# A change to a kernel

A Trainium2 kernel in Tile for eight cores. Each change is traced through the code before it is run; then its result is given, and at the end why.

## The reference

~~~python
import numpy as np
import jax
import jax.numpy as jnp
def _softmax(x, axis=-1):
    return jax.nn.softmax(x, axis=axis)
def _gelu(x):
    return jax.nn.gelu(x, approximate=True)
def _silu(x):
    return jax.nn.silu(x)
def _sigmoid(x):
    return jax.nn.sigmoid(x)
def _layernorm(x, axis=-1, eps=1e-05):
    m = jnp.mean(x, axis=axis, keepdims=True)
    v = jnp.var(x, axis=axis, keepdims=True)
    return (x - m) / jnp.sqrt(v + eps)
def _scatter_add(tgt, idx, src, axis=0):
    return tgt.at[idx].add(src)
def _segment_sum(src, seg, n):
    return jax.ops.segment_sum(src, seg, n)
kernel_name = 'mk_seq_preln_d1_jaxref_r4_2909f6'
def setup_float32(seed: int=0):
    np.random.seed(seed)
    _w = jnp.asarray
    def _L0_attn_setup():
        import jax, jax.numpy as jnp
        import numpy as np
        B, S, D, H = (2, 512, 256, 16)
        HD = D // H
        key = jax.random.key(0)
        k0, k1, k2 = jax.random.split(key, 3)
        return {'x': jax.random.normal(k0, (B, S, D), jnp.float32), 'qkv_w': jax.random.normal(k1, (D, 3 * D), jnp.float32) / np.sqrt(D).astype(np.float32), 'qkv_b': jnp.zeros((3 * D,), jnp.float32), 'out_w': jax.random.normal(k2, (D, D), jnp.float32) / np.sqrt(D).astype(np.float32), 'out_b': jnp.zeros((D,), jnp.float32)}
    _L0_attn_in = _L0_attn_setup()
    def _L0_ffn_setup():
        import jax, jax.numpy as jnp
        import numpy as np
        B, L, D = (2, 256, 256)
        HID, E, K = (512, 8, 2)
        key = jax.random.key(0)
        ks = jax.random.split(key, 4)
        std = 0.02
        return {'x': jax.random.normal(ks[0], (B, L, D), dtype=jnp.float32), 'router_scale': jnp.ones((D,), dtype=jnp.float32), 'router_w': jax.random.normal(ks[1], (D, E), dtype=jnp.float32) * std, 'gating_w': jax.random.normal(ks[2], (E, 2, HID, D), dtype=jnp.float32) * std, 'linear_w': jax.random.normal(ks[3], (E, HID, D), dtype=jnp.float32) * std, 'per_expert_scale': jnp.ones((E,), dtype=jnp.float32)}
    _L0_ffn_in = _L0_ffn_setup()
    _d = {'L0_attn_x': _L0_attn_in['x'], 'L0_attn_qkv_w': _L0_attn_in['qkv_w'], 'L0_attn_qkv_b': _L0_attn_in['qkv_b'], 'L0_attn_out_w': _L0_attn_in['out_w'], 'L0_attn_out_b': _L0_attn_in['out_b'], 'L0_ffn_router_scale': _L0_ffn_in['router_scale'], 'L0_ffn_router_w': _L0_ffn_in['router_w'], 'L0_ffn_gating_w': _L0_ffn_in['gating_w'], 'L0_ffn_linear_w': _L0_ffn_in['linear_w'], 'L0_ffn_per_expert_scale': _L0_ffn_in['per_expert_scale']}
    _x0 = _d['L0_attn_x']
    _d['L0_attn_x'] = jax.random.normal(jax.random.fold_in(jax.random.key(0), 1), (8, 1024, 256), dtype=_x0.dtype)
    del _x0
    return _d
def reference_float32(L0_attn_x, L0_attn_qkv_w, L0_attn_qkv_b, L0_attn_out_w, L0_attn_out_b, L0_ffn_router_scale, L0_ffn_router_w, L0_ffn_gating_w, L0_ffn_linear_w, L0_ffn_per_expert_scale):
    def _L0_attn_ref(x, qkv_w, qkv_b, out_w, out_b):
        import jax, jax.numpy as jnp
        import numpy as np
        B, S, D, H = (2, 512, 256, 16)
        HD = D // H
        b, s, d = x.shape
        h, hd = (H, d // H)
        scale = 1.0 / np.sqrt(hd).astype(np.float32)
        qkv = (x @ qkv_w + qkv_b).reshape(b, s, 3, h, hd)
        q, k, v = (qkv[:, :, 0], qkv[:, :, 1], qkv[:, :, 2])
        logits = jnp.einsum('bqhd,bkhd->bhqk', q, k)
        causal_mask = jnp.triu(jnp.ones((s, s), bool), 1)
        logits = jnp.where(causal_mask, -jnp.inf, logits) * scale
        att = jax.nn.softmax(logits, axis=-1)
        out = jnp.einsum('bhqk,bkhd->bqhd', att, v).reshape(b, s, d)
        return out @ out_w + out_b
    def _L0_ffn_ref(x, router_scale, router_w, gating_w, linear_w, per_expert_scale):
        import jax, jax.numpy as jnp
        import numpy as np
        B, L, D = (2, 256, 256)
        HID, E, K = (512, 8, 2)
        d = x.shape[-1]
        var = jnp.mean(jnp.square(x), axis=-1, keepdims=True)
        r_in = x * jax.lax.rsqrt(var + 1e-06)
        r_in = r_in * jax.lax.rsqrt(jnp.array(d, dtype=r_in.dtype)) * router_scale
        logits = jnp.dot(r_in, router_w).astype(jnp.float32)
        probs = jax.nn.softmax(logits, axis=-1)
        _, top_k_idx = jax.lax.top_k(logits, K)
        indicator = jax.nn.one_hot(top_k_idx, probs.shape[-1], dtype=probs.dtype)
        gate_weights = indicator.sum(axis=-2) * probs
        renorm = jnp.sum(gate_weights, axis=-1, keepdims=True)
        renorm = jnp.where(renorm > 0.0, renorm, 1.0)
        weights = probs / renorm
        top_k_w = jnp.take_along_axis(weights, top_k_idx, axis=-1)
        combine = jnp.einsum('blke,blk->ble', indicator, top_k_w)
        combine = combine * per_expert_scale
        gate0 = jnp.einsum('bld,ehd->bleh', x, gating_w[:, 0])
        gate1 = jnp.einsum('bld,ehd->bleh', x, gating_w[:, 1])
        act = jax.nn.gelu(gate0) * gate1
        out = jnp.einsum('bleh,ehd,ble->bld', act, linear_w, combine)
        return out.astype(x.dtype)
    x = L0_attn_x
    x = x + _L0_attn_ref(_layernorm(x, axis=-1), L0_attn_qkv_w, L0_attn_qkv_b, L0_attn_out_w, L0_attn_out_b)
    x = x + _L0_ffn_ref(_layernorm(x, axis=-1), L0_ffn_router_scale, L0_ffn_router_w, L0_ffn_gating_w, L0_ffn_linear_w, L0_ffn_per_expert_scale)
    return x
_drawn_inputs = setup_float32
def setup_float32(seed=0):
    import zlib
    import numpy as np
    out = dict(_drawn_inputs(seed))
    spreads = {'L0_attn_qkv_b': (0.0, 0.1),
     'L0_attn_out_b': (0.0, 0.1),
     'L0_ffn_router_scale': (1.0, 0.6),
     'L0_ffn_per_expert_scale': (1.0, 0.6)}
    factors = {'L0_ffn_router_w': 3.619, 'L0_ffn_gating_w': 3.128, 'L0_ffn_linear_w': 3.125}
    for name, (base, spread) in spreads.items():
        noise = np.random.default_rng([zlib.crc32(name.encode()), seed]).standard_normal(out[name].shape)
        drawn = base * np.exp(spread * noise) if base else spread * noise
        out[name] = jnp.asarray(drawn.astype(out[name].dtype))
    for name, factor in factors.items():
        out[name] = (out[name] * factor).astype(out[name].dtype)
    return out
def setup_inputs():
    return {k: jnp.asarray(v).astype(jnp.bfloat16) for k, v in setup_float32(0).items()}
def reference(**inputs):
    out = reference_float32(**{k: v.astype(jnp.float32) for k, v in inputs.items()})
    return jax.tree.map(lambda v: v.astype(jnp.bfloat16), out)
~~~

## The kernel

This version passes the check below.

~~~python
import concourse.bass as bass
import concourse.tile as tile
from concourse import mybir
BF = mybir.dt.bfloat16
HF = mybir.dt.float16
F32 = mybir.dt.float32
I32 = mybir.dt.int32
U32 = mybir.dt.uint32
ALU = mybir.AluOpType
ACT = mybir.ActivationFunctionType
ET = mybir.EngineType
NT = 1024
D = 256
H = 16
HD = 16
E = 8
HID = 512
CH = 256
NCH = NT // CH
C = 128
def input_shard_spec():
    return {"L0_attn_x": (("core_a", "core_b", "hbm"), None, None)}
def bcast(ap, n):
    return ap.unsqueeze(len(ap.shape)).to_broadcast(list(ap.shape) + [n])
class K:
    def __init__(self, tc, ins, outs):
        self.tc, self.nc, self.ins, self.outs = tc, tc.nc, ins, outs
    def run(self):
        tc = self.tc
        with (
            tc.sbuf_pool(name="const", bufs=1) as self.cp,
            tc.sbuf_pool(name="work", bufs=2) as self.wp,
            tc.psum_pool(name="ps", bufs=3) as self.ps,
            tc.psum_pool(name="pm", bufs=2) as self.pm,
        ):
            self.setup()
            self.load_x()
            self.load_w()
            for t in range(NCH):
                self.qkv(t)
            for t in range(NCH):
                self.attn(t)
                self.post(t)
                if t > 0:
                    self.moe(t - 1)
                    self.send(t - 1)
            self.moe(NCH - 1)
            self.send(NCH - 1)
    def t(self, pool, shape, dt, name, **kw):
        return pool.tile(shape, dt, name=name, tag=kw.pop("tag", name), **kw)
    def setup(self):
        nc, cp = self.nc, self.cp
        self.ident = self.t(cp, [128, 128], HF, "ident")
        nc.gpsimd.memset(self.ident[:], 1.0)
        nc.gpsimd.affine_select(out=self.ident[:], in_=self.ident[:], compare_op=ALU.is_equal, fill=0.0,
                                base=0, pattern=[[-1, 128]], channel_multiplier=1)
        self.ident32 = self.t(cp, [128, 128], F32, "ident32")
        nc.vector.tensor_copy(self.ident32[:], self.ident[:])
        self.tri = self.t(cp, [128, 128], BF, "tri")
        nc.gpsimd.memset(self.tri[:], 1.0)
        nc.gpsimd.affine_select(out=self.tri[:], in_=self.tri[:], compare_op=ALU.is_gt, fill=0.0,
                                base=0, pattern=[[1, 128]], channel_multiplier=-1)
        self.ones = self.t(cp, [128, 128], BF, "ones")
        nc.vector.memset(self.ones[:], 1.0)
        self.mhalf = self.t(cp, [128, 8], F32, "mhalf")
        nc.vector.memset(self.mhalf[:], -0.5)
        pid_i = self.t(cp, [128, 1], I32, "pid_i")
        nc.gpsimd.iota(pid_i[:], pattern=[[0, 1]], base=0, channel_multiplier=1)
        pid_b = self.t(cp, [128, 1], I32, "pid_b")
        nc.vector.tensor_scalar(pid_b[:], pid_i[:], 16, None, op0=ALU.bitwise_and)
        self.par = self.t(cp, [128, 2], F32, "par")
        nc.vector.tensor_scalar(self.par[:, 0:1], pid_b[:], 0, None, op0=ALU.is_equal)
        nc.vector.tensor_scalar(self.par[:, 1:2], pid_b[:], 16, None, op0=ALU.is_equal)
        io_i = self.t(cp, [128, 8], I32, "io_i")
        nc.gpsimd.iota(io_i[:], pattern=[[1, 8]], base=0, channel_multiplier=0)
        self.iota8 = self.t(cp, [128, 8], F32, "iota8")
        nc.vector.tensor_copy(self.iota8[:], io_i[:])
        self.ebase = self.t(cp, [128, 8], F32, "ebase")
        nc.vector.tensor_scalar(self.ebase[:], self.iota8[:], float(C), None, op0=ALU.mult)
    def load_x(self):
        nc, cp = self.nc, self.cp
        x = self.ins["L0_attn_x"]
        self.x = []
        for t in range(NCH):
            xt = self.t(cp, [128, 2, D], BF, f"x{t}")
            nc.sync.dma_start(out=xt[:], in_=x[0, t * CH:(t + 1) * CH, :].rearrange("(j p) d -> p j d", p=128))
            self.x.append(xt)
    def load_w(self):
        nc, cp, ins = self.nc, self.cp, self.ins
        self.wqkv = self.t(cp, [128, 2, 768], BF, "wqkv")
        nc.scalar.dma_start(out=self.wqkv[:], in_=ins["L0_attn_qkv_w"].rearrange("(k p) n -> p k n", p=128))
        qb = self.t(cp, [128, 6], BF, "qb")
        nc.scalar.dma_start(out=qb[:], in_=ins["L0_attn_qkv_b"].rearrange("(c p) -> p c", p=128), allow_slow_non_contiguous=True)
        self.qb = self.t(cp, [128, 6], F32, "qb32")
        nc.vector.tensor_copy(self.qb[:], qb[:])
        self.kbm = self.t(cp, [128, 2, 2], F32, "kbm")
        for p in range(2):
            for g in range(2):
                nc.vector.tensor_mul(self.kbm[:, p, g:g + 1], self.qb[:, 2 + g:3 + g], self.par[:, p:p + 1])
        self.wo = self.t(cp, [128, 2, D], BF, "wo")
        nc.scalar.dma_start(out=self.wo[:], in_=ins["L0_attn_out_w"].rearrange("(k p) n -> p k n", p=128))
        ob = self.t(cp, [1, D], BF, "ob")
        nc.scalar.dma_start(out=ob[:], in_=ins["L0_attn_out_b"][:].unsqueeze(0))
        vb = self.t(cp, [128, 2], BF, "vb")
        nc.vector.tensor_copy(vb[:], qb[:, 4:6])
        pb = self.t(self.pm, [1, 512], F32, "pb", tag="m")
        for k in range(2):
            nc.tensor.matmul(pb[:, 0:D], lhsT=vb[:, k:k + 1], rhs=self.wo[:, k, :], start=(k == 0), stop=(k == 1))
        ob32 = self.t(cp, [1, D], F32, "ob32")
        nc.vector.tensor_tensor(ob32[:], pb[:, 0:D], ob[:], op=ALU.add)
        self.obh = self.t(cp, [1, D], BF, "obh")
        self.obl = self.t(cp, [1, D], BF, "obl")
        nc.vector.tensor_copy(self.obh[:], ob32[:])
        nc.vector.tensor_tensor(self.obl[:], ob32[:], self.obh[:], op=ALU.subtract)
        rw = self.t(cp, [128, 2, E], BF, "rw")
        nc.scalar.dma_start(out=rw[:], in_=ins["L0_ffn_router_w"].rearrange("(k p) e -> p k e", p=128))
        rsc = self.t(cp, [128, 2], BF, "rsc")
        nc.scalar.dma_start(out=rsc[:], in_=ins["L0_ffn_router_scale"].rearrange("(k p) -> p k", p=128), allow_slow_non_contiguous=True)
        self.wr = self.t(cp, [128, 2, E], F32, "wr")
        for k in range(2):
            nc.vector.tensor_scalar(self.wr[:, k, :], rw[:, k, :], rsc[:, k:k + 1], 1.0 / 16.0, op0=ALU.mult, op1=ALU.mult)
        pes = self.t(cp, [1, E], BF, "pes")
        nc.scalar.dma_start(out=pes[:], in_=ins["L0_ffn_per_expert_scale"][:].unsqueeze(0))
        pp = self.t(self.pm, [128, 512], F32, "pp", tag="m")
        nc.tensor.matmul(pp[:, 0:E], lhsT=self.ones[0:1, :], rhs=pes[:], start=True, stop=True)
        self.pes = self.t(cp, [128, E], F32, "pes32")
        nc.vector.tensor_copy(self.pes[:], pp[:, 0:E])
        self.wg = [[None, None] for _ in range(E)]
        self.wl = []
        gw = ins["L0_ffn_gating_w"]
        for e in range(E):
            for g in range(2):
                w = self.t(cp, [128, 2, HID], BF, f"wg{e}_{g}")
                nc.sync.dma_start_transpose(out=w[:], in_=gw[e, g, :, :])
                self.wg[e][g] = w
        for e in range(E):
            w = self.t(cp, [128, 4, D], BF, f"wl{e}")
            nc.sync.dma_start(out=w[:], in_=ins["L0_ffn_linear_w"][e].rearrange("(m p) d -> p m d", p=128))
            self.wl.append(w)
        zero = self.t(cp, [128, 8 * D], HF, "zero")
        nc.gpsimd.memset(zero[:], 0.0)
        self.xg, self.yg = [], []
        for t in range(NCH):
            xg = nc.dram_tensor(f"xg{t}", [E * C, D], HF)
            yg = nc.dram_tensor(f"yg{t}", [E * C, D], BF)
            nc.sync.dma_start(out=xg[:, :].rearrange("(p j) d -> p (j d)", p=128), in_=zero[:])
            self.xg.append(xg)
            self.yg.append(yg)
        self.qT, self.kT, self.v = {}, {}, {}
        self.x2, self.slot, self.wt = {}, {}, {}
        self.sc = {}
    def ln(self, xin, n, name):
        nc, wp = self.nc, self.wp
        mv = self.t(wp, [128, n, 2], F32, name + "mv")
        for j in range(n):
            st = self.t(wp, [128, 6], F32, name + "st", bufs=4)
            nc.vector.bn_stats(st[:], xin(j))
            nc.vector.bn_aggr(mv[:, j, :], st[:])
        ve = self.t(wp, [128, n], F32, name + "ve")
        nc.gpsimd.tensor_scalar(ve[:], mv[:, :, 1], 1e-5, None, op0=ALU.add)
        rs = self.t(wp, [128, n], F32, name + "rs")
        nc.gpsimd.tensor_tensor(rs[:], ve[:], self.mhalf[:, 0:n], op=ALU.pow)
        return mv, rs
    def qkv(self, t):
        nc, wp, cp = self.nc, self.wp, self.cp
        xt = self.x[t]
        mv, rs = self.ln(lambda j: xt[:, j, :], 2, "a")
        h = self.t(wp, [128, 2, D], HF, "h")
        for j in range(2):
            nc.vector.tensor_scalar(h[:, j, :], xt[:, j, :], mv[:, j, 0:1], rs[:, j:j + 1], op0=ALU.subtract, op1=ALU.mult)
        pt = self.t(self.pm, [128, 2, 2, 128], HF, "pt", tag="m")
        for j in range(2):
            for k in range(2):
                nc.tensor.transpose(pt[:, k, j, :], h[:, j, k * 128:(k + 1) * 128], self.ident[:])
        hT = self.t(wp, [128, 2, CH], HF, "hT")
        nc.vector.tensor_copy(hT[:], pt[:].rearrange("p k j q -> p k (j q)"))
        qT = self.t(cp, [128, 2, CH], HF, f"qT{t}")
        kT = self.t(cp, [128, 2, 2, CH], HF, f"kT{t}")
        v = self.t(cp, [128, 2, H, HD + 1], HF, f"v{t}")
        nc.gpsimd.memset(v[:, :, :, HD:HD + 1], 1.0)
        pq = self.t(self.pm, [128, 2, CH], F32, "pq", tag="m")
        for g in range(2):
            for k in range(2):
                nc.tensor.matmul(pq[:, g, :], lhsT=self.wqkv[:, k, g * 128:(g + 1) * 128], rhs=hT[:, k, :], start=(k == 0), stop=(k == 1))
        for g in range(2):
            nc.scalar.activation(qT[:, g, :], pq[:, g, :], ACT.Identity, bias=self.qb[:, g:g + 1])
        pk = self.t(self.pm, [128, 2, CH], F32, "pk", tag="m")
        for g in range(2):
            for k in range(2):
                nc.tensor.matmul(pk[:, g, :], lhsT=self.wqkv[:, k, 256 + g * 128:256 + (g + 1) * 128], rhs=hT[:, k, :], start=(k == 0), stop=(k == 1))
        for g in range(2):
            for p in range(2):
                nc.vector.tensor_scalar(kT[:, p, g, :], pk[:, g, :], self.par[:, p:p + 1], self.kbm[:, p, g:g + 1], op0=ALU.mult, op1=ALU.add)
        pv = self.t(self.pm, [128, 2, D], F32, "pv", tag="m")
        for j in range(2):
            for k in range(2):
                nc.tensor.matmul(pv[:, j, :], lhsT=hT[:, k, j * 128:(j + 1) * 128], rhs=self.wqkv[:, k, 512:768], start=(k == 0), stop=(k == 1))
        nc.vector.tensor_copy(v[:, :, :, 0:HD], pv[:].rearrange("p j (h d) -> p j h d", h=H))
        self.qT[t], self.kT[t], self.v[t] = qT, kT, v
    def attn(self, t):
        nc, wp = self.nc, self.wp
        qT = self.qT[t]
        at = self.t(wp, [128, 2, D], HF, "at")
        for G in range(2):
            for par in range(2):
                P = {}
                for c in range(t + 1):
                    w = 512 if c < t else 384
                    for half in range(2):
                        s_ps = self.t(self.ps, [128, 2, 512], F32, "s", tag="s")
                        for s2 in range(2):
                            s = half * 2 + s2
                            r = slice(32 * s, 32 * s + 32)
                            nc.tensor.matmul(s_ps[:, s2, 0:256], lhsT=self.kT[c][r, par, G, 0:128], rhs=qT[r, G, :],
                                             start=True, stop=True, tile_position=(32 * s, 0))
                            lo = 0 if c < t else 128
                            nc.tensor.matmul(s_ps[:, s2, 256:256 + 256 - lo], lhsT=self.kT[c][r, par, G, 128:256], rhs=qT[r, G, lo:256],
                                             start=True, stop=True, tile_position=(32 * s, 0))
                        p_sb = self.t(wp, [128, 2, 512], HF, "p", bufs=12)
                        nc.scalar.activation(p_sb[:, :, 0:w], s_ps[:, :, 0:w], ACT.Exp, scale=0.25, bias=-2.0)
                        if c == t:
                            dv = p_sb[:].rearrange("p s (a b) -> p s a b", a=2)[:, :, :, 0:128]
                            nc.gpsimd.affine_select(out=dv, in_=dv, compare_op=ALU.is_ge, fill=0.0, base=0,
                                                    pattern=[[0, 2], [0, 2], [1, 128]], channel_multiplier=-1)
                        P[(c, half)] = p_sb
                acc = self.t(self.pm, [128, 2, 4, HD + 1], F32, "acc", tag="m")
                for s in range(4):
                    hh = 8 * G + 2 * s + par
                    for qb in range(2):
                        n = 2 * t + qb + 1
                        for kb in range(n):
                            c, j = kb // 2, kb % 2
                            if c < t:
                                off = j * 256 + qb * 128
                            else:
                                off = (qb * 128) if j == 0 else 256
                            nc.tensor.matmul(acc[:, qb, s, :], lhsT=P[(c, s // 2)][:, s % 2, off:off + 128],
                                             rhs=self.v[c][:, j, hh, :], start=(kb == 0), stop=(kb == n - 1))
                rec = self.t(wp, [128, 2, 4], F32, "rec")
                nc.vector.reciprocal(rec[:], acc[:, :, :, HD])
                av = at[:].rearrange("p j (g s a d) -> p j g s a d", g=2, s=4, a=2)[:, :, G, :, par, :]
                nc.vector.tensor_tensor(av, acc[:, :, :, 0:HD], bcast(rec[:], HD), op=ALU.mult)
        self.at = at
    def post(self, t):
        nc, wp, cp = self.nc, self.wp, self.cp
        at = self.at
        pt = self.t(self.pm, [128, 2, 2, 128], HF, "pt2", tag="m")
        for j in range(2):
            for k in range(2):
                nc.tensor.transpose(pt[:, k, j, :], at[:, j, k * 128:(k + 1) * 128], self.ident[:])
        aT = self.t(wp, [128, 2, CH], HF, "aT")
        nc.vector.tensor_copy(aT[:], pt[:].rearrange("p k j q -> p k (j q)"))
        po = self.t(self.pm, [128, 2, D], F32, "po", tag="m")
        for j in range(2):
            nc.tensor.matmul(po[:, j, :], lhsT=self.ones[0:1, :], rhs=self.obh[:], start=True, stop=False)
            nc.tensor.matmul(po[:, j, :], lhsT=self.ones[0:1, :], rhs=self.obl[:], start=False, stop=False)
            for k in range(2):
                nc.tensor.matmul(po[:, j, :], lhsT=aT[:, k, j * 128:(j + 1) * 128], rhs=self.wo[:, k, :], start=False, stop=(k == 1))
        x2 = self.t(wp, [128, 2, D], F32, "x2", bufs=3)
        nc.vector.tensor_tensor(x2[:], po[:], self.x[t][:], op=ALU.add)
        self.x2[t] = x2
        mv, rs = self.ln(lambda j: x2[:, j, :], 2, "b")
        h32 = self.t(wp, [128, 2, D], F32, "h32")
        hb = self.t(wp, [128, 2, D], HF, "hb")
        for j in range(2):
            nc.vector.tensor_scalar(h32[:, j, :], x2[:, j, :], mv[:, j, 0:1], rs[:, j:j + 1], op0=ALU.subtract, op1=ALU.mult)
        nc.vector.tensor_copy(hb[:], h32[:])
        rr = self.t(wp, [128, 2], F32, "rr")
        nc.gpsimd.tensor_tensor(rr[:], rs[:], rs[:], op=ALU.mult)
        nc.gpsimd.tensor_tensor(rr[:], rr[:], mv[:, :, 1], op=ALU.mult)
        nc.gpsimd.tensor_scalar(rr[:], rr[:], 1e-6, None, op0=ALU.add)
        nc.gpsimd.tensor_tensor(rr[:], rr[:], self.mhalf[:, 0:2], op=ALU.pow)
        p32 = self.t(self.pm, [128, 2, 2, 128], F32, "p32", tag="m")
        for j in range(2):
            for k in range(2):
                nc.tensor.transpose(p32[:, k, j, :], h32[:, j, k * 128:(k + 1) * 128], self.ident32[:])
        h32T = self.t(wp, [128, 2, CH], F32, "h32T")
        nc.vector.tensor_copy(h32T[:], p32[:].rearrange("p k j q -> p k (j q)"))
        pl = self.t(self.pm, [128, 4, 2, 8], F32, "pl", tag="m")
        for j in range(2):
            for k in range(2):
                nc.tensor.matmul(pl[:, 0, j, :], lhsT=h32T[:, k, j * 128:(j + 1) * 128], rhs=self.wr[:, k, :], start=(k == 0), stop=(k == 1))
        lg = self.t(wp, [128, 2, 8], F32, "lg")
        nc.vector.tensor_copy(lg[:], pl[:, 0, :, :])
        m8 = self.t(wp, [128, 2, 8], F32, "m8")
        i8 = self.t(wp, [128, 2, 8], U32, "i8")
        for j in range(2):
            nc.vector.max(m8[:, j, :], lg[:, j, :])
            nc.vector.max_index(i8[:, j, :], m8[:, j, :], lg[:, j, :])
        i2 = self.t(wp, [128, 2, 2], F32, "i2")
        nc.vector.tensor_copy(i2[:], i8[:, :, 0:2])
        mk = self.t(wp, [128, 2, 2, 8], F32, "mk")
        nc.vector.tensor_tensor(mk[:], self.iota8[:].unsqueeze(1).unsqueeze(1).to_broadcast([128, 2, 2, 8]), bcast(i2[:], 8), op=ALU.is_equal)
        sel = self.t(wp, [128, 2, 8], BF, "sel")
        nc.vector.tensor_tensor(sel[:], mk[:, :, 0, :], mk[:, :, 1, :], op=ALU.add)
        pc = self.t(self.pm, [128, 2, 8], F32, "pc", tag="m")
        nc.tensor.matmul(pc[:, 0, :], lhsT=self.tri[:], rhs=sel[:, 0, :], start=True, stop=True)
        nc.tensor.matmul(pc[:, 1, :], lhsT=self.ones[:], rhs=sel[:, 0, :], start=True, stop=False)
        nc.tensor.matmul(pc[:, 1, :], lhsT=self.tri[:], rhs=sel[:, 1, :], start=False, stop=True)
        ps_ = self.t(wp, [128, 2, 8], F32, "pos")
        nc.vector.tensor_scalar(ps_[:], pc[:], float(C), 1.0e6, op0=ALU.is_ge, op1=ALU.mult)
        nc.vector.tensor_tensor(ps_[:], ps_[:], pc[:], op=ALU.add)
        nc.vector.tensor_tensor(ps_[:], ps_[:], self.ebase[:].unsqueeze(1).to_broadcast([128, 2, 8]), op=ALU.add)
        tmp = self.t(wp, [128, 2, 2, 8], F32, "tmp")
        nc.vector.tensor_tensor(tmp[:], mk[:], ps_[:].unsqueeze(2).to_broadcast([128, 2, 2, 8]), op=ALU.mult)
        sl = self.t(wp, [128, 2, 2], F32, "sl")
        nc.vector.tensor_reduce(sl[:], tmp[:], axis=mybir.AxisListType.X, op=ALU.add)
        slot = self.t(wp, [128, 4], U32, "slot", bufs=3)
        nc.vector.tensor_copy(slot[:], sl[:].rearrange("p j w -> p (j w)"))
        self.slot[t] = slot
        scat = []
        for j in range(2):
            for w in range(2):
                ins_ = nc.gpsimd.indirect_dma_start(
                    out=self.xg[t][:, :], out_offset=bass.IndirectOffsetOnAxis(ap=slot[:, 2 * j + w:2 * j + w + 1], axis=0),
                    in_=hb[:, j, :], in_offset=None, bounds_check=E * C - 1, oob_is_err=False)
                for prev in scat:
                    self.tc.declare_no_dep(ins_.ins, prev.ins, reason="rows of two scatters never coincide")
                scat.append(ins_)
        wt = self.t(wp, [128, 2, 2], F32, "wt", bufs=3)
        dl = self.t(wp, [128, 2], F32, "dl")
        nc.vector.tensor_tensor(dl[:], m8[:, :, 1], m8[:, :, 0], op=ALU.subtract)
        nc.vector.tensor_tensor(dl[:], dl[:], rr[:], op=ALU.mult)
        ex = self.t(wp, [128, 2], F32, "ex")
        nc.scalar.activation(ex[:], dl[:], ACT.Exp)
        dn = self.t(wp, [128, 2], F32, "dn")
        nc.vector.tensor_scalar(dn[:], ex[:], 1.0, None, op0=ALU.add)
        nc.vector.reciprocal(wt[:, :, 0], dn[:])
        nc.vector.tensor_tensor(wt[:, :, 1], wt[:, :, 0], ex[:], op=ALU.mult)
        tmp2 = self.t(wp, [128, 2, 2, 8], F32, "tmp2")
        nc.vector.tensor_tensor(tmp2[:], mk[:], self.pes[:].unsqueeze(1).unsqueeze(1).to_broadcast([128, 2, 2, 8]), op=ALU.mult)
        pe = self.t(wp, [128, 2, 2], F32, "pe")
        nc.vector.tensor_reduce(pe[:], tmp2[:], axis=mybir.AxisListType.X, op=ALU.add)
        nc.vector.tensor_tensor(wt[:], wt[:], pe[:], op=ALU.mult)
        self.wt[t] = wt
    def moe(self, t):
        nc, wp, cp = self.nc, self.wp, self.cp
        S = E * C
        nb = S // 128
        xs = self.t(wp, [128, nb, D], HF, "xs", bufs=1)
        nc.sync.dma_start(out=xs[:], in_=self.xg[t][:, :].rearrange("(b p) d -> p b d", p=128))
        xT = self.t(wp, [128, 2, S], HF, "xT")
        for k in range(2):
            pt = self.t(self.pm, [128, nb, 128], HF, "pt3", tag="m")
            for b in range(nb):
                nc.tensor.transpose(pt[:, b, :], xs[:, b, k * 128:(k + 1) * 128], self.ident[:])
            nc.vector.tensor_copy(xT[:, k, :], pt[:].rearrange("p b q -> p (b q)"))
        g0 = self.t(wp, [128, E, 4, C], BF, "g0", bufs=1)
        for e in range(E):
            pg = self.t(self.pm, [128, 4, C], F32, "pg", tag="m")
            for m in range(4):
                for k in range(2):
                    nc.tensor.matmul(pg[:, m, :], lhsT=self.wg[e][0][:, k, m * 128:(m + 1) * 128], rhs=xT[:, k, e * C:(e + 1) * C], start=(k == 0), stop=(k == 1))
            nc.vector.tensor_copy(g0[:, e, :, :], pg[:])
        ge = self.t(wp, [128, E, 4, C], BF, "ge", bufs=1)
        nc.scalar.activation(ge[:], g0[:], ACT.Gelu_apprx_tanh)
        ys = self.t(wp, [C, E, D], BF, "ys")
        for e2 in range(E // 2):
            py = self.t(self.pm, [C, 2, D], F32, "py", tag="m")
            for i in range(2):
                e = e2 * 2 + i
                pg = self.t(self.pm, [128, 4, C], F32, "pg1", tag="m")
                for m in range(4):
                    for k in range(2):
                        nc.tensor.matmul(pg[:, m, :], lhsT=self.wg[e][1][:, k, m * 128:(m + 1) * 128], rhs=xT[:, k, e * C:(e + 1) * C], start=(k == 0), stop=(k == 1))
                ac = self.t(wp, [128, 4, C], BF, "ac", bufs=3)
                nc.vector.tensor_tensor(ac[:], pg[:], ge[:, e, :, :], op=ALU.mult)
                for m in range(4):
                    nc.tensor.matmul(py[:, i, :], lhsT=ac[:, m, :], rhs=self.wl[e][:, m, :], start=(m == 0), stop=(m == 3))
            nc.vector.tensor_copy(ys[:, 2 * e2:2 * e2 + 2, :], py[:])
        nc.sync.dma_start(out=self.yg[t][:, :].rearrange("(e c) d -> c e d", e=E), in_=ys[:])
        slot, wt, x2 = self.slot[t], self.wt[t], self.x2[t]
        res = self.t(wp, [128, 2, D], BF, "res")
        for j in range(2):
            g = []
            for w in range(2):
                gt = self.t(wp, [128, D], BF, f"gt{w}", bufs=4)
                nc.gpsimd.indirect_dma_start(
                    out=gt[:], out_offset=None, in_=self.yg[t][:, :],
                    in_offset=bass.IndirectOffsetOnAxis(ap=slot[:, 2 * j + w:2 * j + w + 1], axis=0),
                    bounds_check=E * C - 1, oob_is_err=False)
                g.append(gt)
            y = self.t(wp, [128, D], F32, "y")
            nc.vector.scalar_tensor_tensor(y[:], g[0][:], wt[:, j, 0:1], x2[:, j, :], op0=ALU.mult, op1=ALU.add)
            nc.vector.scalar_tensor_tensor(res[:, j, :], g[1][:], wt[:, j, 1:2], y[:], op0=ALU.mult, op1=ALU.add)
        self.res = res
    def send(self, t):
        nc, tc, wp = self.nc, self.tc, self.wp
        res = self.res
        ev = self.t(wp, [128, 8, 2, D], BF, "ev")
        with tc.collective(replica_groups=[list(range(8))], shared_outs=[ev[:]], sems=1) as cc:
            (recv,) = cc.sems
            cc.remote_dma_broadcast_einops(ev[:].rearrange("p r j d -> p r (j d)"), res[:].rearrange("p j d -> p (j d)"), remote_sem=recv, repeat="R p f -> S p R f")
            cc.wait_inc(recv, 16, acquire=[ev[:]])
        out = self.outs[0]
        for j in range(2):
            nc.sync.dma_start(out=out[:, t * CH + j * 128:t * CH + (j + 1) * 128, :].rearrange("r p d -> p r d"), in_=ev[:, :, j, :])
def kernel(tc, ins, outs):
    K(tc, ins, outs).run()
~~~

## The check

Each version is built for the chip and then run in the instruction-level simulator with its race detector on. The run must end, and the outputs must be finite and agree with the reference within bounds. A version can fail by a data race, a semaphore race, a deadlock, NaN or inf, wrong values, a read of memory that it has not written, or a refusal by the build. The simulator fills memory that was never written with NaN and refuses most reads of bytes that still belong to an earlier tile. Tile gives a tile its slot at its first write; tiles of one tag take their slots in the order in which the code first writes them, while other ready work may be reordered; a deadlock over slots is found when the kernel is built. The race detector takes semaphore waits and drains, with what follows from them, as order. Queue order serves between TensorE's matmuls and transposes, except in the row-tile case below; on another engine it does not order a compute instruction's write after an earlier compute instruction's read, whatever the distance. It also counts as data races, when nothing orders them, two engines on one PSUM bank and 32-partition quadrant, reads included; two matmuls from different row tiles of one tiling mode into one bank and quadrant; and two Pool instructions in which different Q7 cores both read or both write the same 16 partitions, the cores being counted from each operand's start partition. A wait on an engine's compute instruction covers its earlier compute instructions. Most reads of SBUF or PSUM bytes last written under another tensor's name are refused, padding included.

## Change 1, to the kernel above

~~~diff
--- before.py
+++ after.py
@@ -33,19 +33,49 @@
             tc.psum_pool(name="ps", bufs=3) as self.ps,
             tc.psum_pool(name="pm", bufs=2) as self.pm,
         ):
+            self.load_x()
             self.setup()
-            self.load_x()
             self.load_w()
-            for t in range(NCH):
-                self.qkv(t)
-            for t in range(NCH):
-                self.attn(t)
-                self.post(t)
-                if t > 0:
-                    self.moe(t - 1)
-                    self.send(t - 1)
-            self.moe(NCH - 1)
-            self.send(NCH - 1)
+            self.load_w2()
+            with tc.manual_schedule():
+                self.program()
+    def program(self):
+        q = [self.qkv(0), self.qkv(1)]
+        while q:
+            q = [g for g in q if next(g, 0) is None]
+        batches = []
+        for t in range(NCH):
+            for G in range(2):
+                for par in range(2):
+                    for c in [t] + list(range(t)):
+                        batches.append((t, G, par, c))
+        nb = len(batches)
+        units = []
+        chains = []
+        qk = [self.qkv(2), self.qkv(3)]
+        self.scores(batches[0])
+        for n, (t, G, par, c) in enumerate(batches):
+            if n + 1 < nb:
+                tn = batches[n + 1][0]
+                if tn != t and tn >= 2:
+                    for _ in qk[tn - 2]:
+                        pass
+                self.scores(batches[n + 1])
+            if n + 1 == nb or batches[n + 1][1:3] != (G, par):
+                self.av(t, G, par)
+                if n + 1 == nb or batches[n + 1][0] != t:
+                    chains.append(self.post(t, self.at[t], units, chains))
+            if t < 2:
+                next(qk[t], 0)
+            chains = [g for g in chains if next(g, 0) is None]
+            left = nb - n
+            k = -(-len(units) // left) if t < 3 else -(-len(units) // left)
+            for _ in range(min(len(units), max(2, min(k, 4)))):
+                units.pop(0)()
+        while chains or units:
+            if units:
+                units.pop(0)()
+            chains = [g for g in chains if next(g, 0) is None]
     def t(self, pool, shape, dt, name, **kw):
         return pool.tile(shape, dt, name=name, tag=kw.pop("tag", name), **kw)
     def setup(self):
@@ -125,6 +155,8 @@
         nc.tensor.matmul(pp[:, 0:E], lhsT=self.ones[0:1, :], rhs=pes[:], start=True, stop=True)
         self.pes = self.t(cp, [128, E], F32, "pes32")
         nc.vector.tensor_copy(self.pes[:], pp[:, 0:E])
+    def load_w2(self):
+        nc, cp, ins = self.nc, self.cp, self.ins
         self.wg = [[None, None] for _ in range(E)]
         self.wl = []
         gw = ins["L0_ffn_gating_w"]
@@ -148,7 +180,8 @@
             self.yg.append(yg)
         self.qT, self.kT, self.v = {}, {}, {}
         self.x2, self.slot, self.wt = {}, {}, {}
-        self.sc = {}
+        self.at = {}
+        self.P = {}
     def ln(self, xin, n, name):
         nc, wp = self.nc, self.wp
         mv = self.t(wp, [128, n, 2], F32, name + "mv")
@@ -168,12 +201,14 @@
         h = self.t(wp, [128, 2, D], HF, "h")
         for j in range(2):
             nc.vector.tensor_scalar(h[:, j, :], xt[:, j, :], mv[:, j, 0:1], rs[:, j:j + 1], op0=ALU.subtract, op1=ALU.mult)
+        yield
         pt = self.t(self.pm, [128, 2, 2, 128], HF, "pt", tag="m")
         for j in range(2):
             for k in range(2):
                 nc.tensor.transpose(pt[:, k, j, :], h[:, j, k * 128:(k + 1) * 128], self.ident[:])
         hT = self.t(wp, [128, 2, CH], HF, "hT")
         nc.vector.tensor_copy(hT[:], pt[:].rearrange("p k j q -> p k (j q)"))
+        yield
         qT = self.t(cp, [128, 2, CH], HF, f"qT{t}")
         kT = self.t(cp, [128, 2, 2, CH], HF, f"kT{t}")
         v = self.t(cp, [128, 2, H, HD + 1], HF, f"v{t}")
@@ -184,6 +219,7 @@
                 nc.tensor.matmul(pq[:, g, :], lhsT=self.wqkv[:, k, g * 128:(g + 1) * 128], rhs=hT[:, k, :], start=(k == 0), stop=(k == 1))
         for g in range(2):
             nc.scalar.activation(qT[:, g, :], pq[:, g, :], ACT.Identity, bias=self.qb[:, g:g + 1])
+        yield
         pk = self.t(self.pm, [128, 2, CH], F32, "pk", tag="m")
         for g in range(2):
             for k in range(2):
@@ -191,75 +227,76 @@
         for g in range(2):
             for p in range(2):
                 nc.vector.tensor_scalar(kT[:, p, g, :], pk[:, g, :], self.par[:, p:p + 1], self.kbm[:, p, g:g + 1], op0=ALU.mult, op1=ALU.add)
+        yield
         pv = self.t(self.pm, [128, 2, D], F32, "pv", tag="m")
         for j in range(2):
             for k in range(2):
                 nc.tensor.matmul(pv[:, j, :], lhsT=hT[:, k, j * 128:(j + 1) * 128], rhs=self.wqkv[:, k, 512:768], start=(k == 0), stop=(k == 1))
         nc.vector.tensor_copy(v[:, :, :, 0:HD], pv[:].rearrange("p j (h d) -> p j h d", h=H))
         self.qT[t], self.kT[t], self.v[t] = qT, kT, v
-    def attn(self, t):
+    def scores(self, bt):
         nc, wp = self.nc, self.wp
+        t, G, par, c = bt
         qT = self.qT[t]
-        at = self.t(wp, [128, 2, D], HF, "at")
-        for G in range(2):
-            for par in range(2):
-                P = {}
-                for c in range(t + 1):
-                    w = 512 if c < t else 384
-                    for half in range(2):
-                        s_ps = self.t(self.ps, [128, 2, 512], F32, "s", tag="s")
-                        for s2 in range(2):
-                            s = half * 2 + s2
-                            r = slice(32 * s, 32 * s + 32)
-                            nc.tensor.matmul(s_ps[:, s2, 0:256], lhsT=self.kT[c][r, par, G, 0:128], rhs=qT[r, G, :],
-                                             start=True, stop=True, tile_position=(32 * s, 0))
-                            lo = 0 if c < t else 128
-                            nc.tensor.matmul(s_ps[:, s2, 256:256 + 256 - lo], lhsT=self.kT[c][r, par, G, 128:256], rhs=qT[r, G, lo:256],
-                                             start=True, stop=True, tile_position=(32 * s, 0))
-                        p_sb = self.t(wp, [128, 2, 512], HF, "p", bufs=12)
-                        nc.scalar.activation(p_sb[:, :, 0:w], s_ps[:, :, 0:w], ACT.Exp, scale=0.25, bias=-2.0)
-                        if c == t:
-                            dv = p_sb[:].rearrange("p s (a b) -> p s a b", a=2)[:, :, :, 0:128]
-                            nc.gpsimd.affine_select(out=dv, in_=dv, compare_op=ALU.is_ge, fill=0.0, base=0,
-                                                    pattern=[[0, 2], [0, 2], [1, 128]], channel_multiplier=-1)
-                        P[(c, half)] = p_sb
-                acc = self.t(self.pm, [128, 2, 4, HD + 1], F32, "acc", tag="m")
-                for s in range(4):
-                    hh = 8 * G + 2 * s + par
-                    for qb in range(2):
-                        n = 2 * t + qb + 1
-                        for kb in range(n):
-                            c, j = kb // 2, kb % 2
-                            if c < t:
-                                off = j * 256 + qb * 128
-                            else:
-                                off = (qb * 128) if j == 0 else 256
-                            nc.tensor.matmul(acc[:, qb, s, :], lhsT=P[(c, s // 2)][:, s % 2, off:off + 128],
-                                             rhs=self.v[c][:, j, hh, :], start=(kb == 0), stop=(kb == n - 1))
-                rec = self.t(wp, [128, 2, 4], F32, "rec")
-                nc.vector.reciprocal(rec[:], acc[:, :, :, HD])
-                av = at[:].rearrange("p j (g s a d) -> p j g s a d", g=2, s=4, a=2)[:, :, G, :, par, :]
-                nc.vector.tensor_tensor(av, acc[:, :, :, 0:HD], bcast(rec[:], HD), op=ALU.mult)
-        self.at = at
-    def post(self, t):
+        w = 512 if c < t else 384
+        lo = 0 if c < t else 128
+        for half in range(2):
+            s_ps = self.t(self.ps, [128, 2, 512], F32, "s", tag="s")
+            for kb in range(2):
+                for s2 in range(2):
+                    s = half * 2 + s2
+                    r = slice(32 * s, 32 * s + 32)
+                    o = slice(0, 256) if kb == 0 else slice(256, 512 - lo)
+                    nc.tensor.matmul(s_ps[:, s2, o], lhsT=self.kT[c][r, par, G, kb * 128:(kb + 1) * 128],
+                                     rhs=qT[r, G, (lo if kb else 0):256], start=True, stop=True, tile_position=(32 * s, 0))
+            p_sb = self.t(wp, [128, 2, 512], HF, "p", bufs=12)
+            nc.scalar.activation(p_sb[:, :, 0:w], s_ps[:, :, 0:w], ACT.Exp, scale=0.25, bias=-2.0)
+            if c == t:
+                dv = p_sb[:].rearrange("p s (a b) -> p s a b", a=2)[:, :, :, 0:128]
+                nc.gpsimd.affine_select(out=dv, in_=dv, compare_op=ALU.is_ge, fill=0.0, base=0,
+                                        pattern=[[0, 2], [0, 2], [1, 128]], channel_multiplier=-1)
+            self.P[(c, half)] = p_sb
+    def av(self, t, G, par):
+        nc, wp = self.nc, self.wp
+        P = self.P
+        if t not in self.at:
+            self.at[t] = self.t(wp, [128, 2, D], HF, "at")
+        at = self.at[t]
+        acc = self.t(self.pm, [128, 2, 4, HD + 1], F32, "acc", tag="m")
+        for s in range(4):
+            hh = 8 * G + 2 * s + par
+            for qb in range(2):
+                kbs = [2 * t + j for j in range(qb + 1)] + list(range(2 * t))
+                for i, kb in enumerate(kbs):
+                    c, j = kb // 2, kb % 2
+                    off = (j * 256 + qb * 128) if c < t else (qb * 128 if j == 0 else 256)
+                    nc.tensor.matmul(acc[:, qb, s, :], lhsT=P[(c, s // 2)][:, s % 2, off:off + 128],
+                                     rhs=self.v[c][:, j, hh, :], start=(i == 0), stop=(i == len(kbs) - 1))
+        rec = self.t(wp, [128, 2, 4], F32, "rec")
+        nc.vector.reciprocal(rec[:], acc[:, :, :, HD])
+        av = at[:].rearrange("p j (g s a d) -> p j g s a d", g=2, s=4, a=2)[:, :, G, :, par, :]
+        nc.vector.tensor_tensor(av, acc[:, :, :, 0:HD], bcast(rec[:], HD), op=ALU.mult)
+    def post(self, t, at, units, chains):
         nc, wp, cp = self.nc, self.wp, self.cp
-        at = self.at
         pt = self.t(self.pm, [128, 2, 2, 128], HF, "pt2", tag="m")
         for j in range(2):
             for k in range(2):
                 nc.tensor.transpose(pt[:, k, j, :], at[:, j, k * 128:(k + 1) * 128], self.ident[:])
         aT = self.t(wp, [128, 2, CH], HF, "aT")
         nc.vector.tensor_copy(aT[:], pt[:].rearrange("p k j q -> p k (j q)"))
+        yield
         po = self.t(self.pm, [128, 2, D], F32, "po", tag="m")
         for j in range(2):
             nc.tensor.matmul(po[:, j, :], lhsT=self.ones[0:1, :], rhs=self.obh[:], start=True, stop=False)
             nc.tensor.matmul(po[:, j, :], lhsT=self.ones[0:1, :], rhs=self.obl[:], start=False, stop=False)
             for k in range(2):
                 nc.tensor.matmul(po[:, j, :], lhsT=aT[:, k, j * 128:(j + 1) * 128], rhs=self.wo[:, k, :], start=False, stop=(k == 1))
-        x2 = self.t(wp, [128, 2, D], F32, "x2", bufs=3)
+        yield
+        x2 = self.t(wp, [128, 2, D], F32, "x2", bufs=4)
         nc.vector.tensor_tensor(x2[:], po[:], self.x[t][:], op=ALU.add)
         self.x2[t] = x2
         mv, rs = self.ln(lambda j: x2[:, j, :], 2, "b")
+        yield
         h32 = self.t(wp, [128, 2, D], F32, "h32")
         hb = self.t(wp, [128, 2, D], HF, "hb")
         for j in range(2):
@@ -270,18 +307,21 @@
         nc.gpsimd.tensor_tensor(rr[:], rr[:], mv[:, :, 1], op=ALU.mult)
         nc.gpsimd.tensor_scalar(rr[:], rr[:], 1e-6, None, op0=ALU.add)
         nc.gpsimd.tensor_tensor(rr[:], rr[:], self.mhalf[:, 0:2], op=ALU.pow)
+        yield
         p32 = self.t(self.pm, [128, 2, 2, 128], F32, "p32", tag="m")
         for j in range(2):
             for k in range(2):
                 nc.tensor.transpose(p32[:, k, j, :], h32[:, j, k * 128:(k + 1) * 128], self.ident32[:])
         h32T = self.t(wp, [128, 2, CH], F32, "h32T")
         nc.vector.tensor_copy(h32T[:], p32[:].rearrange("p k j q -> p k (j q)"))
+        yield
         pl = self.t(self.pm, [128, 4, 2, 8], F32, "pl", tag="m")
         for j in range(2):
             for k in range(2):
                 nc.tensor.matmul(pl[:, 0, j, :], lhsT=h32T[:, k, j * 128:(j + 1) * 128], rhs=self.wr[:, k, :], start=(k == 0), stop=(k == 1))
         lg = self.t(wp, [128, 2, 8], F32, "lg")
         nc.vector.tensor_copy(lg[:], pl[:, 0, :, :])
+        yield
         m8 = self.t(wp, [128, 2, 8], F32, "m8")
         i8 = self.t(wp, [128, 2, 8], U32, "i8")
         for j in range(2):
@@ -293,6 +333,7 @@
         nc.vector.tensor_tensor(mk[:], self.iota8[:].unsqueeze(1).unsqueeze(1).to_broadcast([128, 2, 2, 8]), bcast(i2[:], 8), op=ALU.is_equal)
         sel = self.t(wp, [128, 2, 8], BF, "sel")
         nc.vector.tensor_tensor(sel[:], mk[:, :, 0, :], mk[:, :, 1, :], op=ALU.add)
+        yield
         pc = self.t(self.pm, [128, 2, 8], F32, "pc", tag="m")
         nc.tensor.matmul(pc[:, 0, :], lhsT=self.tri[:], rhs=sel[:, 0, :], start=True, stop=True)
         nc.tensor.matmul(pc[:, 1, :], lhsT=self.ones[:], rhs=sel[:, 0, :], start=True, stop=False)
@@ -305,9 +346,10 @@
         nc.vector.tensor_tensor(tmp[:], mk[:], ps_[:].unsqueeze(2).to_broadcast([128, 2, 2, 8]), op=ALU.mult)
         sl = self.t(wp, [128, 2, 2], F32, "sl")
         nc.vector.tensor_reduce(sl[:], tmp[:], axis=mybir.AxisListType.X, op=ALU.add)
-        slot = self.t(wp, [128, 4], U32, "slot", bufs=3)
+        slot = self.t(wp, [128, 4], U32, "slot", bufs=4)
         nc.vector.tensor_copy(slot[:], sl[:].rearrange("p j w -> p (j w)"))
         self.slot[t] = slot
+        yield
         scat = []
         for j in range(2):
             for w in range(2):
@@ -317,7 +359,7 @@
                 for prev in scat:
                     self.tc.declare_no_dep(ins_.ins, prev.ins, reason="rows of two scatters never coincide")
                 scat.append(ins_)
-        wt = self.t(wp, [128, 2, 2], F32, "wt", bufs=3)
+        wt = self.t(wp, [128, 2, 2], F32, "wt", bufs=4)
         dl = self.t(wp, [128, 2], F32, "dl")
         nc.vector.tensor_tensor(dl[:], m8[:, :, 1], m8[:, :, 0], op=ALU.subtract)
         nc.vector.tensor_tensor(dl[:], dl[:], rr[:], op=ALU.mult)
@@ -333,65 +375,106 @@
         nc.vector.tensor_reduce(pe[:], tmp2[:], axis=mybir.AxisListType.X, op=ALU.add)
         nc.vector.tensor_tensor(wt[:], wt[:], pe[:], op=ALU.mult)
         self.wt[t] = wt
-    def moe(self, t):
-        nc, wp, cp = self.nc, self.wp, self.cp
+        yield
+        xs = self.t(wp, [128, E * C // 128, D], HF, "xs", bufs=1)
+        nc.sync.dma_start(out=xs[:], in_=self.xg[t][:, :].rearrange("(b p) d -> p b d", p=128))
+        for _ in range(3):
+            yield
+        units.extend(self.moe(t, xs, chains))
+    def moe(self, t, xs, chains):
+        nc, wp = self.nc, self.wp
         S = E * C
         nb = S // 128
-        xs = self.t(wp, [128, nb, D], HF, "xs", bufs=1)
-        nc.sync.dma_start(out=xs[:], in_=self.xg[t][:, :].rearrange("(b p) d -> p b d", p=128))
+        us = []
         xT = self.t(wp, [128, 2, S], HF, "xT")
-        for k in range(2):
+        ge = self.t(wp, [128, E, 4, C], BF, "ge", bufs=1)
+        ys = self.t(wp, [C, E, D], BF, "ys")
+        last = t == NCH - 1
+        def tr(k):
             pt = self.t(self.pm, [128, nb, 128], HF, "pt3", tag="m")
             for b in range(nb):
                 nc.tensor.transpose(pt[:, b, :], xs[:, b, k * 128:(k + 1) * 128], self.ident[:])
             nc.vector.tensor_copy(xT[:, k, :], pt[:].rearrange("p b q -> p (b q)"))
-        g0 = self.t(wp, [128, E, 4, C], BF, "g0", bufs=1)
-        for e in range(E):
-            pg = self.t(self.pm, [128, 4, C], F32, "pg", tag="m")
+        def gate(e, g, pg):
             for m in range(4):
                 for k in range(2):
-                    nc.tensor.matmul(pg[:, m, :], lhsT=self.wg[e][0][:, k, m * 128:(m + 1) * 128], rhs=xT[:, k, e * C:(e + 1) * C], start=(k == 0), stop=(k == 1))
-            nc.vector.tensor_copy(g0[:, e, :, :], pg[:])
-        ge = self.t(wp, [128, E, 4, C], BF, "ge", bufs=1)
-        nc.scalar.activation(ge[:], g0[:], ACT.Gelu_apprx_tanh)
-        ys = self.t(wp, [C, E, D], BF, "ys")
-        for e2 in range(E // 2):
-            py = self.t(self.pm, [C, 2, D], F32, "py", tag="m")
-            for i in range(2):
-                e = e2 * 2 + i
-                pg = self.t(self.pm, [128, 4, C], F32, "pg1", tag="m")
-                for m in range(4):
-                    for k in range(2):
-                        nc.tensor.matmul(pg[:, m, :], lhsT=self.wg[e][1][:, k, m * 128:(m + 1) * 128], rhs=xT[:, k, e * C:(e + 1) * C], start=(k == 0), stop=(k == 1))
-                ac = self.t(wp, [128, 4, C], BF, "ac", bufs=3)
-                nc.vector.tensor_tensor(ac[:], pg[:], ge[:, e, :, :], op=ALU.mult)
-                for m in range(4):
-                    nc.tensor.matmul(py[:, i, :], lhsT=ac[:, m, :], rhs=self.wl[e][:, m, :], start=(m == 0), stop=(m == 3))
-            nc.vector.tensor_copy(ys[:, 2 * e2:2 * e2 + 2, :], py[:])
-        nc.sync.dma_start(out=self.yg[t][:, :].rearrange("(e c) d -> c e d", e=E), in_=ys[:])
+                    nc.tensor.matmul(pg[:, m * C:(m + 1) * C], lhsT=self.wg[e][g][:, k, m * 128:(m + 1) * 128], rhs=xT[:, k, e * C:(e + 1) * C],
+                                     start=(k == 0), stop=(k == 1))
+        def gate0():
+            for e in range(E):
+                pg = self.t(self.pm, [128, 4 * C], F32, "pg", tag="m")
+                gate(e, 0, pg)
+                nc.scalar.activation(ge[:, e, :, :].rearrange("p m c -> p (m c)"), pg[:], ACT.Gelu_apprx_tanh)
+        acs, pys = {}, {}
+        def gate1(e):
+            pg = self.t(self.pm, [128, 4 * C], F32, "pg1", tag="m")
+            gate(e, 1, pg)
+            mul(e, pg[:])
+        def mul(e, pg):
+            ac = self.t(wp, [128, 4, C], BF, "ac", bufs=3)
+            nc.vector.tensor_tensor(ac[:].rearrange("p m c -> p (m c)"), pg, ge[:, e, :, :].rearrange("p m c -> p (m c)"), op=ALU.mult)
+            acs[e] = ac
+        def both(e):
+            pg = self.t(self.ps, [128, 2, 512], F32, "pg2", tag="s")
+            gate(e, 0, pg[:, 0, :])
+            nc.scalar.activation(ge[:, e, :, :].rearrange("p m c -> p (m c)"), pg[:, 0, :], ACT.Gelu_apprx_tanh)
+            gate(e, 1, pg[:, 1, :])
+            mul(e, pg[:, 1, :])
+        def down(e):
+            if e % 2 == 0:
+                pys[e // 2] = self.t(self.pm, [C, 2, D], F32, "py", tag="m")
+            py = pys[e // 2]
+            for m in range(4):
+                nc.tensor.matmul(py[:, e % 2, :], lhsT=acs[e][:, m, :], rhs=self.wl[e][:, m, :], start=(m == 0), stop=(m == 3))
+            if e % 2 == 1:
+                nc.vector.tensor_copy(ys[:, e - 1:e + 1, :], py[:])
+            if e == E - 1:
+                nc.sync.dma_start(out=self.yg[t][:, :].rearrange("(e c) d -> c e d", e=E), in_=ys[:])
+                chains.append(self.combine(t))
+        us.append(lambda: tr(0))
+        us.append(lambda: tr(1))
+        if last:
+            seq = []
+            for e in range(E + 2):
+                if e < E:
+                    seq.append((both, e))
+                if e >= 2:
+                    seq.append((down, e - 2))
+        else:
+            us.append(gate0)
+            seq = []
+            for e in range(0, E, 2):
+                seq += [(gate1, e), (gate1, e + 1), (down, e), (down, e + 1)]
+        for f, e in seq:
+            us.append(lambda f=f, e=e: f(e))
+        return us
+    def combine(self, t):
+        nc, tc, wp = self.nc, self.tc, self.wp
+        yield
         slot, wt, x2 = self.slot[t], self.wt[t], self.x2[t]
         res = self.t(wp, [128, 2, D], BF, "res")
-        for j in range(2):
-            g = []
+        g = {}
+        for j in range(2):
             for w in range(2):
                 gt = self.t(wp, [128, D], BF, f"gt{w}", bufs=4)
                 nc.gpsimd.indirect_dma_start(
                     out=gt[:], out_offset=None, in_=self.yg[t][:, :],
                     in_offset=bass.IndirectOffsetOnAxis(ap=slot[:, 2 * j + w:2 * j + w + 1], axis=0),
                     bounds_check=E * C - 1, oob_is_err=False)
-                g.append(gt)
+                g[j, w] = gt
+        yield
+        yield
+        for j in range(2):
             y = self.t(wp, [128, D], F32, "y")
-            nc.vector.scalar_tensor_tensor(y[:], g[0][:], wt[:, j, 0:1], x2[:, j, :], op0=ALU.mult, op1=ALU.add)
-            nc.vector.scalar_tensor_tensor(res[:, j, :], g[1][:], wt[:, j, 1:2], y[:], op0=ALU.mult, op1=ALU.add)
-        self.res = res
-    def send(self, t):
-        nc, tc, wp = self.nc, self.tc, self.wp
-        res = self.res
+            nc.vector.scalar_tensor_tensor(y[:], g[j, 0][:], wt[:, j, 0:1], x2[:, j, :], op0=ALU.mult, op1=ALU.add)
+            nc.vector.scalar_tensor_tensor(res[:, j, :], g[j, 1][:], wt[:, j, 1:2], y[:], op0=ALU.mult, op1=ALU.add)
         ev = self.t(wp, [128, 8, 2, D], BF, "ev")
         with tc.collective(replica_groups=[list(range(8))], shared_outs=[ev[:]], sems=1) as cc:
             (recv,) = cc.sems
             cc.remote_dma_broadcast_einops(ev[:].rearrange("p r j d -> p r (j d)"), res[:].rearrange("p j d -> p (j d)"), remote_sem=recv, repeat="R p f -> S p R f")
             cc.wait_inc(recv, 16, acquire=[ev[:]])
+        for _ in range(4):
+            yield
         out = self.outs[0]
         for j in range(2):
             nc.sync.dma_start(out=out[:, t * CH + j * 128:t * CH + (j + 1) * 128, :].rearrange("r p d -> p r d"), in_=ev[:, :, j, :])
~~~

### Trace

1. The hunks in order.
   - `run`: `load_x` now comes before `setup`. `load_w2` is split out of `load_w`. A `program()` under `tc.manual_schedule()` drives generators, a `units` list and a `chains` list.
   - `load_w2` holds the tail of the old function: wg, wl, xg, yg and the dictionaries. `self.at` and `self.P` become dictionaries.
   - `qkv` gains four yields. `attn` splits into `scores` (tag "s", 2 banks, 3 slots; "p", 12 slots) and `av` (tag "m").
   - `post` gains yields and raises x2, slot and wt to 4 bufs. It loads xs itself and then extends `units`.
   - `moe` returns closures. g0 goes away, and Gelu reads PSUM directly. `both` uses tag "s".
   - `combine` merges the gathers, the broadcast and the store to `self.outs[0]`.

2. Names and load order. `load_x` needs only `cp` and `ins`. `load_w2` runs before `program`, so `self.P`, `self.at`, `self.wg` and `self.yg` exist by then. The first loop advances qkv(0) and qkv(1) to their ends, which sets `self.qT[0]`, `self.qT[1]` and the k and v entries.

3. Does qkv(2) finish before its scores? There are 40 batches: t=0 is n=0..3, t=1 is n=4..11, t=2 is n=12..23, t=3 is n=24..39. `next(qk[t], 0)` takes four steps of qkv(2) at n=0..3. At n=11, `tn = 2` and `for _ in qk[tn - 2]` drains it before `self.scores(batches[12])`. qkv(3) takes its five steps at n=4..8. Its hT is the second of two live hT tiles, so bufs=2 holds.

4. PSUM in `scores`. `s_ps` is [128,2,512] fp32, two banks, with `s2` picking the bank and `s = half * 2 + s2` the row tile. In half 0, row tile 0 writes bank 0 only and row tile 1 writes bank 1 only. Swapping the kb and s2 loops keeps each bank of one `s_ps` tile with one row tile, so no conflict arises between row tiles within a tile. In `both`, gate 0 is in bank 0 and gate 1 in bank 1. Total PSUM is 3×2 + 2 = 8 banks.

5. Which P tiles does `av` read? At n=0 the batch is (0,0,0,0). The loop first calls `self.scores(batches[1])`, which is (0,0,1,0), and only then `self.av(0, 0, 0)`. `scores` ends with `self.P[(c, half)] = p_sb`, keyed without G or par. So P[(0,0)] and P[(0,1)] already name the tiles of par=1 when `av` for par=0 takes `P[(c, s // 2)]`. The values are probabilities of other heads against the v of head hh.

6. The same holds at a middle trip. For t=2, G=0, par=0 the batches have c = 2,0,1. After c=1 (n=14), batch 15 has c=2 and replaces P[(2, half)] before `av(2,0,0)`. For the last combination of a t, the next batch has c=t+1, a fresh key, so that one is right. Three of four head groups per t therefore mix diagonal chunks of the wrong heads. The result stays finite: all tiles are written, and the ones column still yields a positive sum. This is a wrong-values fault in the attention.

7. Do the slots of "p" suffice? At t=3 eight tiles are live plus two of the next batch, ten of 12. Once displaced, a tile has no later reader. No deadlock comes from there.

8. Slots of tag "m" across yields. Two tiles stay open: `po` (written in step 2 of `post`, read in step 3) and `py` (from an even `down` to the odd one). Could both be open while a third is wanted?
   - post(0) has po open over n=4..5, before any unit.
   - post(1) has it over n=12..13, also before units, since units first arrive at post(0)'s 13th step, n=15.
   - moe(0) has 19 units, two per trip from n=15: down(6) is at n=23, down(7) at n=24.
   - post(2) writes po at n=24 while py is open. `scores` uses tag "s" and `av` is not due until n=27. The next unit is down(7), which closes py before `tr(0)` of moe(1) wants a slot.
   - moe(1) ends at n=33. moe(2) arrives at n=35, goes four per trip and ends at n=39. post(3) writes po after that.

   With slots taken from the free pool, two are enough at every point.

9. Single-slot tiles. xs(1) is loaded at n=20, after `tr(1)` of moe(0) at n=15. xs(2) is loaded at n=32, after moe(1)'s transposes at n=24..25. ge of moe(1) is written after gate1(7) of moe(0), by the FIFO of `units`. Nothing here waits on a later instruction.

10. Who advances `combine`? `down(7)` runs `chains.append(self.combine(t))`, where `chains` is the argument handed to `moe` from `post`. That argument was bound at `self.post(t, self.at[t], units, chains)`, at n=3 for t=0. Call that list object L.

11. In the same trip, `chains = [g for g in chains if next(g, 0) is None]` builds a new list M and rebinds the local name of `program`. The generator post(0) still holds L. At n=24, down(7) of moe(0) appends combine(0) to L. The loop by then iterates a list about twenty rebindings later. `units` is only popped and extended, never rebound, so the unit closures do run.

12. Could any combine survive? post(1) takes its list at n=11, post(2) at n=23 and post(3) at n=39, and each is followed at once by the rebinding. The final `while chains or units` loop rebinds too, and moe(3)'s down(7) appends to the list of n=39. Its test sees the newest list, empty, and ends. All four `combine` generators are created and never advanced.

13. What goes missing? `combine` holds the only `indirect_dma_start` gathers, the collective and the only store: `nc.sync.dma_start(out=out[:, t * CH + j * 128:...` with `out = self.outs[0]`. No other line writes the output, so the whole output tensor stays as the simulator filled it, NaN.

14. Remaining places. Gelu from PSUM into SBUF bf16 is legal for ScalarE, which may read PSUM of any dtype. `mul` has one PSUM input and one SBUF input, within the one-PSUM-input rule the Trainium skill's PSUM page gives for VectorE. SBUF shrinks by 8 KiB of g0 against about 2 KiB for x2.

15. Weighing. Two faults are certain on every schedule. The overwritten keys of `self.P` would give wrong finite attention, but nothing computed reaches an output, because the combines sit in abandoned lists. The compared output is thus expected to be unwritten memory, NaN in all entries. The remaining doubt is only whether unwritten output counts as NaN or as an unwritten read; the finiteness test should meet it as NaN.

Verdict before the run: it produces NaN or inf (chance of passing: 2 in 100).

### Result

The version gave wrong values.

~~~text
AssertionError: relative error 1.000000e+00 > 2e-2
assert 1.0 < 0.02
~~~

## Trying a fix

Steps 10 to 13 found it: no combine runs, so nothing is stored. Relative error 1.0 against 2e-2 fits an all-zero output, likely its initial content, not the expected NaN. Both rebindings of `chains` need in-place assignment; step 5's `self.P` keys need G and par.

~~~diff
--- before.py
+++ after.py
@@ -68,5 +68,5 @@
             if t < 2:
                 next(qk[t], 0)
-            chains = [g for g in chains if next(g, 0) is None]
+            chains[:] = [g for g in chains if next(g, 0) is None]
             left = nb - n
             k = -(-len(units) // left) if t < 3 else -(-len(units) // left)
@@ -76,5 +76,5 @@
             if units:
                 units.pop(0)()
-            chains = [g for g in chains if next(g, 0) is None]
+            chains[:] = [g for g in chains if next(g, 0) is None]
     def t(self, pool, shape, dt, name, **kw):
         return pool.tile(shape, dt, name=name, tag=kw.pop("tag", name), **kw)
@@ -256,5 +256,5 @@
                 nc.gpsimd.affine_select(out=dv, in_=dv, compare_op=ALU.is_ge, fill=0.0, base=0,
                                         pattern=[[0, 2], [0, 2], [1, 128]], channel_multiplier=-1)
-            self.P[(c, half)] = p_sb
+            self.P[(G, par, c, half)] = p_sb
     def av(self, t, G, par):
         nc, wp = self.nc, self.wp
@@ -271,5 +271,5 @@
                     c, j = kb // 2, kb % 2
                     off = (j * 256 + qb * 128) if c < t else (qb * 128 if j == 0 else 256)
-                    nc.tensor.matmul(acc[:, qb, s, :], lhsT=P[(c, s // 2)][:, s % 2, off:off + 128],
+                    nc.tensor.matmul(acc[:, qb, s, :], lhsT=P[(G, par, c, s // 2)][:, s % 2, off:off + 128],
                                      rhs=self.v[c][:, j, hh, :], start=(i == 0), stop=(i == len(kbs) - 1))
         rec = self.t(wp, [128, 2, 4], F32, "rec")
~~~

With one list object kept, each `down(7)` appends its combine where `program` advances it, and the final loop drains the last. Distinct keys give `av` its own head group; at t=3 ten of the 12 "p" slots are in use. The gathers, broadcasts and stores now run for the first time under `manual_schedule`, so an ordering or slot fault there could appear. `combine` takes no PSUM, and its tiles fit their buffers, so a pass is likely. Chance of passing: 85 in 100.

The patched version passed the check.

The pass confirms the two repairs together: the list changed in place, and the `self.P` keys with `G` and `par`. No run tested either alone, and the patched version was not run on a chip. The patch cures both faults. It gives up no part of the change and adds no wait of its own; the interleaving and the early `scores` of the next batch stay.

## Why change 1 failed

The deciding rule is Python's: assigning a name does not alter the object that others hold. It comes from the code. That the untouched output reads as zero is inferred from the message, not printed. The base kernel called `self.moe` and `self.send` directly, with no list to lose.

The second fault, which the first one hid, has a rule of the same kind: a dictionary entry names only the last tile stored under its key, so a reader issued later takes the newer tile. Tile then orders the accesses to the tile that was actually named, and no wait can restore the intended one. Before the change, `P = {}` was made anew for each `G` and `par`, and the products came before the next pair's scores in the code.

A chip would be harmed too (not run): the failing program contains no instruction that writes the output.

The trace in hindsight. Steps 10 to 12 reach the real cause, and their trip numbers recount correctly. Step 13 went wrong only in the last clause of its last sentence, "the whole output tensor stays as the simulator filled it, NaN". It carried the rule for never-written memory over to the external output without checking. No printed line settles that buffer's initial contents. The finite error contradicts NaN and fits zeros, so the class was wrong values. Step 15 noticed the doubt but weighed only NaN against an unwritten read, and left out a finite fill.

The second fault, steps 5 and 6, is real in the code but was hidden in the failing run, since no attention result reached the output. In the patched version, later scores replace no entry that `av` still needs. The slot counts of steps 7 and 8 are consistent with its pass.

To carry over. When straight-line calls become generators that append to a shared work list, check that the driver and the appenders keep using the same list object, for instance by changing it in place, and that the step holding the output store is really advanced. When work for the next batch is issued ahead, check that it stores under no key of a shared dictionary whose entry is still to be read. Do not assume that an external output that is never stored will read as NaN.
